# A change to a kernel

A Trainium2 kernel in Tile for eight cores. Each change is traced through the code before it is run; then its result is given, and at the end why.

## The inputs

From the reference program:

~~~python
kernel_name = 'mk_xattn_seq_d2_seqx_r2_b4c051'
~~~

The reference program's inputs, by name, type and shape, before any split over the cores:

~~~text
x: bfloat16 [4, 1024, 512]
ctx_1024: bfloat16 [4, 64, 512]
L0_xattn_Wq_s: bfloat16 [16, 512, 32]
L0_xattn_bq_s: bfloat16 [16, 32]
L0_xattn_Wk_s: bfloat16 [16, 512, 32]
L0_xattn_bk_s: bfloat16 [16, 32]
L0_xattn_Wv_s: bfloat16 [16, 512, 32]
L0_xattn_bv_s: bfloat16 [16, 32]
L0_xattn_W1: bfloat16 [512, 512]
L0_xattn_b1: bfloat16 [512]
L0_xattn_g1: bfloat16 [512]
L0_xattn_be1: bfloat16 [512]
L0_xattn_Wq_c: bfloat16 [16, 512, 32]
L0_xattn_bq_c: bfloat16 [16, 32]
L0_xattn_Wk_c: bfloat16 [16, 512, 32]
L0_xattn_bk_c: bfloat16 [16, 32]
L0_xattn_Wv_c: bfloat16 [16, 512, 32]
L0_xattn_bv_c: bfloat16 [16, 32]
L0_xattn_W2: bfloat16 [512, 512]
L0_xattn_b2: bfloat16 [512]
L0_xattn_g2: bfloat16 [512]
L0_xattn_be2: bfloat16 [512]
L0_xattn_g3: bfloat16 [512]
L0_xattn_be3: bfloat16 [512]
L0_xattn_Wf1: bfloat16 [512, 2048]
L0_xattn_bf1: bfloat16 [2048]
L0_xattn_Wf2: bfloat16 [2048, 512]
L0_xattn_bf2: bfloat16 [512]
L1_xattn_Wt: bfloat16 [512, 512]
L1_xattn_bt: bfloat16 [512]
L1_xattn_Wv: bfloat16 [512, 512]
L1_xattn_bv: bfloat16 [512]
L1_xattn_Wg: bfloat16 [512, 1024]
L1_xattn_bg: bfloat16 [512]
L1_xattn_gamma: bfloat16 [512]
L1_xattn_beta: bfloat16 [512]
~~~

## The kernel

This version passes the check below.

~~~python
import numpy as np
import ml_dtypes
from concourse import mybir, bass
from concourse.libnrt import PhysicalAddress, get_dma_mask_from_physical, logical_to_physical_core_id
F = mybir.ActivationFunctionType
A = mybir.AluOpType
AX = mybir.AxisListType
BF = mybir.dt.bfloat16
F32 = mybir.dt.float32
SC = float(np.sqrt(32.0))
def input_shard_spec():
    b = (("core_a", "core_b"), None, None)
    return {"x": b, "ctx_1024": b}
def phys_of(arm, rank):
    return logical_to_physical_core_id(arm.logical - arm.logical % 8 + rank, arm.node_id_4, trn_type="TRN2")
def xfer(arm, rank, src, dst, sem, n):
    m = get_dma_mask_from_physical(arm.pa.phys, phys_of(arm, rank))
    es = [e for e in range(16) if m >> e & 1][:n]
    assert len(es) == n
    pa = PhysicalAddress.from_phys(phys_of(arm, rank))
    return bass.RemoteDMATransfer(dma_engine_mask=sum(1 << e for e in es), srcs=[src],
                                  dsts=[bass.Dst(dst, rid=pa.rid, pnc=pa.pnc, write_sem=sem)])
def const_arrays():
    i128 = np.eye(128)
    mask = np.zeros((2, 128, 64))
    for c in range(2):
        for k in range(64):
            mask[c, k, k:] = 1
            mask[c, 64 + k, min(64, k + 1 - c):] = 1
    E = np.zeros((128, 4, 32))
    SEL = np.zeros((128, 4, 128))
    EC = np.zeros((128, 8, 128))
    for g in range(4):
        E[:, g, g] = 1
        for r in range(4):
            SEL[32 * r + g, g, 32 * r:32 * r + 32] = 1
            hp, i = divmod(r, 2)
            EC[64 * i:64 * i + 64, 2 * g + hp, 32 * r + g] = 1
            if g == 0:
                EC[64 * i:64 * i + 64, hp, 32 * r + 4:32 * r + 32] = 1
    E[:, 0, 4:] = 1
    c2 = np.concatenate([E.reshape(128, -1), SEL.reshape(128, -1), EC.reshape(128, -1)], 1)
    b = ml_dtypes.bfloat16
    return i128.astype(b), mask.astype(b), c2.astype(b)
def kernel(tc, ins, outs):
    nc = tc.nc
    out = outs[0]
    L0 = lambda n: ins["L0_xattn_" + n]
    L1 = lambda n: ins["L1_xattn_" + n]
    identd, maskd, c2d = [nc.inline_tensor(a, name=n) for a, n in zip(const_arrays(), ("identd", "maskd", "c2d"))]
    with tc.sbuf_pool(name="sb", bufs=1) as sb, tc.psum_pool(name="ps", bufs=1) as pp, \
            nc.allow_non_contiguous_dma("parameter columns"):
        KS = sb.tile([128, 2, 4, 512], BF, name="KS")
        Vb = sb.tile([128, 8, 512], BF, name="Vb")
        A8 = sb.tile([128, 8], F32, name="A8")
        every = sb.tile([128, 8, 4, 512], BF, name="every")
        shared = [KS[:, 1], Vb[64:128], A8[:, 4:8], every[:]]
        with tc.collective(replica_groups=[list(range(8))], shared_outs=shared, sems=7) as cc:
            body(tc, nc, ins, out, L0, L1, identd, maskd, c2d, sb, pp, KS, Vb, A8, every, cc)
def body(tc, nc, ins, out, L0, L1, identd, maskd, c2d, sb, pp, KS, Vb, A8, every, cc):
    V, S, T, G = nc.vector, nc.scalar, nc.tensor, nc.gpsimd
    dma = nc.sync.dma_start
    def st(shape, dt, name, tag=None, bufs=1):
        return sb.tile(shape, dt, name=name, tag=tag or name, bufs=bufs)
    def mmt(shape, dt=F32, tag="mm"):
        return pp.tile(shape, dt, name=tag, tag=tag, bufs=2)
    def mm(o, lhsT, rhs, start, stop):
        T.matmul(o, lhsT=lhsT, rhs=rhs, start=start, stop=stop, skip_group_check=True)
    def send_pair(src, dst, i, n=16):
        for arm in tc.SwitchCoreId([mybir.EngineType.Pool], n=128):
            r = arm.logical % 8
            cc.remote_dma_fused([xfer(arm, r ^ 1, src, dst, cc.sems[i].sem, n)])
        cc.wait_inc(cc.sems[i], n, acquire=[dst])
    S.preload_act_table_set("natural_log_exp_and_others")
    pid = nc.sync.partition_id()
    xt = st([128, 4, 512], BF, "xt")
    xsrc = ins["x"][0].rearrange("(t p two) c -> two p t c", p=128, two=2)[bass.ds(pid % 2, 1)].rearrange("o p t c -> p (o t) c")
    for t in range(4):
        dma(out=xt[:, t, :], in_=xsrc[:, t, :])
    ident = st([128, 128], BF, "ident")
    S.dma_start(out=ident[:], in_=identd[:, :])
    def col4(n, eng):
        a = st([128, 4], BF, n + "b")
        eng.dma_start(out=a[:], in_=L0(n).rearrange("(p j) -> p j", j=4))
        return a
    gb = {n: col4(n, S) for n in ("g1", "be1")}
    def wqkv(n, tag=None, eng=nc.sync):
        w = st([128, 16, 4, 32], BF, n, tag)
        eng.dma_start(out=w[:], in_=L0(n).rearrange("h (p j) d -> p h j d", j=4))
        return w
    def jhd(w, n, tag):
        o = st([128, 4, 512], BF, n, tag)
        for j in range(4):
            G.tensor_copy(o[:, j, :].rearrange("p (h d) -> p h d", d=32), w[:, :, j, :])
        return o
    Wk = jhd(wqkv("Wk_s", "wraw", S), "Wkt", "wA")
    Wv = wqkv("Wv_s", "wB")
    Wq = jhd(wqkv("Wq_s", "OT"), "Wqt", "wC")
    mask = st([128, 64], BF, "mask")
    dma(out=mask[:], in_=maskd[bass.ds(pid % 2, 1)].rearrange("o p c -> (o p) c"))
    NR = 40
    PR = st([NR, 128], BF, "PR")
    row = 0
    cidx = {}
    for n, src, k in (("bq_s", L0("bq_s").rearrange("h d -> (h d)"), 4), ("bq_c", L0("bq_c").rearrange("h d -> (h d)"), 4), ("bv_s", L0("bv_s").rearrange("h d -> (h d)"), 4),
                      ("bv_c", L0("bv_c").rearrange("h d -> (h d)"), 4), ("bf1", L0("bf1"), 16), ("bv", L1("bv"), 4), ("bt", L1("bt"), 4)):
        dma(out=PR[row:row + k, :], in_=src.rearrange("(g p) -> g p", p=128))
        cidx[n] = row
        row += k
    c2 = st([128, 128 + 512 + 1024], BF, "c2")
    dma(out=c2[:], in_=c2d[:, :])
    E_ = [c2[:, 32 * g:32 * g + 32] for g in range(4)]
    SEL = [c2[:, 128 + 128 * g:256 + 128 * g] for g in range(4)]
    EC = [c2[:, 640 + 128 * q:768 + 128 * q] for q in range(8)]
    for n in ("g2", "be2", "g3", "be3"):
        gb[n] = col4(n, nc.sync)
    ctx = st([64, 512], BF, "ctx")
    dma(out=ctx[:], in_=ins["ctx_1024"][0])
    Wkc = jhd(wqkv("Wk_c", "wraw"), "Wkct", "Wkct")
    Wvc = wqkv("Wv_c")
    def wfull(ap, n, k, tag=None):
        w = st([128, k, ap.shape[1]], BF, n, tag)
        dma(out=w[:], in_=ap.rearrange("(g p) n -> p g n", p=128))
        return w
    W1 = wfull(L0("W1"), "W1", 4)
    rows = st([1, 3, 512], BF, "rows")
    for i, ap in enumerate((L0("b1"), L0("b2"), L1("bg"))):
        dma(out=rows[:, i, :], in_=ap.rearrange("(o n) -> o n", o=1))
    Wt = wfull(L1("Wt"), "Wt", 4)
    Wg = wfull(L1("Wg"), "Wg", 4)
    Wf1 = st([128, 4, 2048], BF, "Wf1")
    dma(out=Wf1[:], in_=L0("Wf1").rearrange("(p j) n -> p j n", j=4))
    Wf2 = wfull(L0("Wf2"), "Wf2", 16)
    bcr = {}
    for n, ap in (("bf2", L0("bf2")), ("gamma", L1("gamma")), ("beta", L1("beta"))):
        bcr[n] = st([128, 512], BF, n + "_bc")
        dma(out=bcr[n][:], in_=ap[:].partition_broadcast(128))
    eps = st([128, 1], F32, "eps")
    V.memset(eps[:], 1e-5)
    mhalf = st([128, 1], F32, "mhalf")
    V.memset(mhalf[:], -0.5)
    one1 = st([1, 128], BF, "one1")
    V.memset(one1[:], 1.0)
    onef = st([128, 128], F32, "onef")
    G.memset(onef[:], 1.0)
    KcBD = st([128, 4, 2, 128], BF, "KcBD")
    VcBD = st([128, 4, 2, 128], BF, "VcBD")
    G.memset(KcBD[:], 0.0)
    G.memset(VcBD[:], 0.0)
    gf = {}
    for n in gb:
        gf[n] = st([128, 4], F32, n + "f")
    def stats(src):
        s6 = st([128, 6], F32, "s6", bufs=4)
        mv = st([128, 2], F32, "mv", bufs=6)
        V.bn_stats(s6[:], src)
        V.bn_aggr(mv[:], s6[:])
        return mv
    def rstd_act(mv):
        S.activation(mv[:, 1:2], mv[:, 1:2], F.Ln, bias=eps[:])
        S.activation(mv[:, 1:2], mv[:, 1:2], F.Exp, scale=-0.5)
    def ln_T(srcs, g, be, dst, evac):
        pT = mmt([128, 4, 256], BF)
        for i, src in enumerate(srcs):
            mv = stats(src)
            rstd_act(mv)
            xn = st([128, 512], BF, "xn", bufs=3)
            V.tensor_scalar(xn[:], src, mv[:, 0:1], mv[:, 1:2], op0=A.subtract, op1=A.mult)
            for j in range(4):
                T.transpose(pT[:, j, 128 * i:128 * i + 128], xn[:, j::4], ident[:])
        for j in range(4):
            if evac[j] == "v":
                V.tensor_scalar(dst[:, j, :], pT[:, j, :], g[:, j:j + 1], be[:, j:j + 1], op0=A.mult, op1=A.add)
            else:
                S.activation(dst[:, j, :], pT[:, j, :], F.Identity, scale=g[:, j:j + 1], bias=be[:, j:j + 1])
    for n in ("g1", "be1"):
        V.tensor_copy(gf[n][:], gb[n][:])
    xT1 = st([128, 4, 512], BF, "xT1")
    for h in range(2):
        ln_T([xt[:, 2 * h, :], xt[:, 2 * h + 1, :]], gf["g1"], gf["be1"], xT1[:, :, 256 * h:256 * h + 256], "vsvs")
    for g in range(4):
        ps = mmt([128, 512], tag="s")
        for j in range(4):
            mm(ps[:], Wk[:, j, 128 * g:128 * g + 128], xT1[:, j, :], j == 0, j == 3)
        (V.tensor_copy if g % 2 else S.copy)(KS[:, 0, g, :], ps[:])
    send_pair(KS[:, 0], KS[:, 1], 0)
    KT = st([128, 4, 8, 2, 64], BF, "KT")
    for sl in range(2):
        for g in range(4):
            V.tensor_copy(KT[:, g, :, sl, :], KS[:, sl, g, :].rearrange("p (k c) -> p k c", c=64))
    for t in range(4):
        ps = mmt([128, 512], tag="s")
        for j in range(4):
            mm(ps[:], xT1[:, j, 128 * t:128 * t + 128], Wv[:, :, j, :], j == 0, j == 3)
        V.tensor_copy(Vb[0:64, 2 * t, :], ps[0:64, :])
        S.copy(Vb[0:64, 2 * t + 1, :], ps[64:128, :])
    send_pair(Vb[0:64], Vb[64:128], 1)
    pcol = mmt([128, NR], BF)
    T.transpose(pcol[:], PR[:], ident[0:NR, 0:NR])
    cols = st([128, NR], F32, "cols")
    V.tensor_copy(cols[:], pcol[:])
    col = lambda n, k: cols[:, cidx[n] + k:cidx[n] + k + 1]
    QT = st([128, 4, 512], BF, "QT")
    for g in range(4):
        ps = mmt([128, 512], tag="s")
        for j in range(4):
            mm(ps[:], Wq[:, j, 128 * g:128 * g + 128], xT1[:, j, :], j == 0, j == 3)
        if g % 2:
            V.tensor_scalar(QT[:, g, :], ps[:], col("bq_s", g), None, op0=A.add)
        else:
            S.activation(QT[:, g, :], ps[:], F.Identity, bias=col("bq_s", g))
    OT = st([128, 4, 512], BF, "OT")
    def normalise(D, Ou, dst):
        Rf = st([128, 256], F32, "Rf")
        V.reciprocal(Rf[:], D)
        Rb = st([128, 256], BF, "Rb")
        V.tensor_copy(Rb[:], Rf[:])
        for gg in range(2):
            B = mmt([128, 2, 256])
            for k in range(2):
                mm(B[:, k, :], SEL[2 * gg + k], Rb[:], True, True)
            V.tensor_tensor(dst[:, 2 * gg:2 * gg + 2, :], Ou[:, 2 * gg:2 * gg + 2, :], B[:], op=A.mult)
    def attn(h):
        q0 = 256 * h
        units = [[0, 1, 3], [2]] if h == 0 else [[0, 1], [2, 3], [4, 5, 7], [6]]
        D = pp.tile([128, 256], F32, name="D", tag="D", bufs=1)
        Ou = st([128, 4, 256], BF, "Ou")
        for g in range(4):
            O = pp.tile([128, 256], F32, name="O", tag="O", bufs=1)
            for ui, u in enumerate(units):
                lay, off = [], 0
                for kb in u:
                    lo = max(q0, 64 * kb)
                    n = q0 + 256 - lo
                    lay.append((kb, lo, n, off))
                    off += n
                P = st([128, 4, 512], BF, "P", bufs=2)
                for hp in range(2):
                    Sp = pp.tile([128, 2, 512], F32, name="s", tag="s", bufs=2)
                    for kb, lo, n, of in lay:
                        for i in range(2):
                            r = 2 * hp + i
                            mm(Sp[:, i, of:of + n], KT[32 * r:32 * r + 32, g, kb].rearrange("p s c -> p (s c)"),
                               QT[32 * r:32 * r + 32, g, lo:lo + n], True, True)
                    S.activation(P[:, 2 * hp:2 * hp + 2, 0:off], Sp[:, :, 0:off], F.Exp, scale=SC)
                for kb, lo, n, of in lay:
                    if kb >= 4 * h:
                        G.tensor_tensor(P[:, :, of:of + 64], P[:, :, of:of + 64],
                                        mask[:].unsqueeze(1).to_broadcast([128, 4, 64]), op=A.mult)
                for kb, lo, n, of in lay:
                    first = kb == 0
                    last = ui == len(units) - 1 and kb == u[-1]
                    for r in range(4):
                        mm(O[32 * r:32 * r + 32, lo - q0:], Vb[:, kb, 128 * g + 32 * r:128 * g + 32 * r + 32],
                           P[:, r, of:of + n], first, last)
                    for r in range(4):
                        mm(D[32 * r:32 * r + 32, lo - q0:], E_[g], P[:, r, of:of + n], first and g == 0, last and g == 3)
            V.tensor_copy(Ou[:, g, :], O[:])
        normalise(D[:], Ou, OT[:, :, q0:q0 + 256])
    attn(0)
    ctxT = st([128, 4, 64], BF, "ctxT")
    pT = mmt([128, 4, 64], BF)
    for j in range(4):
        T.transpose(pT[:, j, :], ctx[:, j::4], ident[0:64, 0:64])
    V.tensor_copy(ctxT[:], pT[:])
    ps = mmt([128, 4, 64])
    for g in range(4):
        for j in range(4):
            mm(ps[:, g, :], Wkc[:, j, 128 * g:128 * g + 128], ctxT[:, j, :], j == 0, j == 3)
    for r in range(4):
        V.tensor_copy(KcBD[32 * r:32 * r + 32, :, r // 2, 64 * (r % 2):64 * (r % 2) + 64], ps[32 * r:32 * r + 32])
    ps = mmt([64, 4, 2, 2, 32])
    for j in range(4):
        mm(ps[:].rearrange("p a b c d -> p (a b c d)"), ctxT[:, j, :], Wvc[:, :, j, :], j == 0, j == 3)
    for hp in range(2):
        for i in range(2):
            V.tensor_copy(VcBD[64 * i:64 * i + 64, :, hp, 64 * hp + 32 * i:64 * hp + 32 * i + 32], ps[:, :, hp, i, :])
    W2 = wfull(L0("W2"), "W2", 4, "wA")
    Wqc = jhd(wqkv("Wq_c", "wraw"), "Wqct", "wB")
    for n in ("g2", "be2", "g3", "be3"):
        G.tensor_copy(gf[n][:], gb[n][:])
    colb = st([128, 12, 128], BF, "colb")
    for i, n in enumerate(("bv_s", "bv_c", "bt")):
        for g in range(4):
            G.tensor_scalar(colb[:, 4 * i + g, :], onef[:], col(n, g), None, op0=A.mult)
    bbc = st([128, 2, 512], F32, "bbc")
    for i, w in enumerate((W1, W2)):
        ps = mmt([128, 512])
        for g in range(4):
            mm(ps[:], colb[:, 4 * i + g, :], w[:, g, :], g == 0, False)
        mm(ps[:], one1[:], rows[:, i, :], False, True)
        V.tensor_copy(bbc[:, i, :], ps[:])
    R = st([128, 4, 512], F32, "R")
    for t in range(4):
        G.tensor_tensor(R[:, t, :], xt[:, t, :], bbc[:, 0, :], op=A.add)
    Wvl = wfull(L1("Wv"), "Wvl", 4, "wraw")
    s64 = st([64, 128], BF, "s64")
    G.memset(s64[:], 1.0 / 64)
    ps = mmt([128, 512])
    mm(ps[:], s64[:], ctx[:], True, True)
    pooled = st([128, 512], F32, "pooled", "cbc")
    V.tensor_copy(pooled[:], ps[:])
    vpc = st([128, 4], F32, "vpc")
    junk = st([128, 512], BF, "junk")
    for t in range(4):
        V.tensor_tensor_reduce(out=junk[:], in0=Wvl[:, t, :], in1=pooled[:], scale=1.0, scalar=0.0, op0=A.mult, op1=A.add,
                               accum_out=vpc[:, t:t + 1])
    V.tensor_tensor(vpc[:], vpc[:], cols[:, cidx["bv"]:cidx["bv"] + 4], op=A.add)
    def col_to_bc(c4, dst, scale):
        ps = mmt([128, 512])
        for t in range(4):
            dg = st([128, 128], F32, "dg", bufs=2)
            G.tensor_scalar(dg[:], ident[:], c4[:, t:t + 1], scale, op0=A.mult, op1=A.mult)
            mm(ps[:, 128 * t:128 * t + 128], onef[:], dg[:], True, True)
        V.tensor_copy(dst[:], ps[:])
    vph = st([128, 512], F32, "vph")
    col_to_bc(vpc, vph, 0.5)
    vpl = st([128, 4], F32, "vpl")
    vphi = st([128, 4], BF, "vphi")
    G.tensor_copy(vphi[:], vpc[:])
    G.tensor_tensor(vpl[:], vpc[:], vphi[:], op=A.subtract)
    vphf = st([128, 4], F32, "vphf")
    G.tensor_copy(vphf[:], vphi[:])
    vcb = st([128, 8, 128], BF, "vcb", "Ou")
    for t in range(4):
        G.tensor_scalar(vcb[:, t, :], onef[:], vphf[:, t:t + 1], None, op0=A.mult)
        G.tensor_scalar(vcb[:, 4 + t, :], onef[:], vpl[:, t:t + 1], None, op0=A.mult)
    ps = mmt([128, 512])
    for k in range(8):
        mm(ps[:], vcb[:, k, :], Wt[:, k % 4, :], k == 0, k == 7)
    u = st([128, 512], F32, "u")
    V.tensor_copy(u[:], ps[:])
    wc = st([128, 4], F32, "wc")
    for t in range(4):
        V.tensor_tensor_reduce(out=junk[:], in0=Wg[:, t, 512:1024], in1=vph[:], scale=1.0, scalar=0.0, op0=A.mult, op1=A.add,
                               accum_out=wc[:, t:t + 1])
    wbc = st([128, 512], F32, "wbc")
    col_to_bc(wc, wbc, 2.0)
    WgT = st([128, 4, 512], BF, "WgT", "Wv_c")
    for k in range(4):
        pT = mmt([128, 512], BF)
        for t in range(4):
            T.transpose(pT[:, 128 * t:128 * t + 128], Wg[:, t, 128 * k:128 * k + 128], ident[:])
        V.tensor_copy(WgT[:, k, :], pT[:])
    ps = mmt([128, 512])
    for k in range(4):
        mm(ps[:], colb[:, 8 + k, :], WgT[:, k, :], k == 0, False)
    mm(ps[:], one1[:], rows[:, 2, :], False, True)
    cbc = st([128, 512], F32, "cbc")
    V.tensor_copy(cbc[:], ps[:])
    MT = st([128, 4, 512], BF, "MT", "wC")
    for j in range(4):
        ps = mmt([128, 512])
        for k in range(4):
            mm(ps[:], Wt[:, k, j::4], WgT[:, k, :], k == 0, k == 3)
        V.tensor_copy(MT[:, j, :], ps[:])
    attn(1)
    zpre = st([128, 4, 512], F32, "zpre", "Wg")
    def post(h):
        tl = (2 * h, 2 * h + 1)
        ts = slice(256 * h, 256 * h + 256)
        for t in tl:
            ps = mmt([128, 512])
            for g in range(4):
                mm(ps[:], OT[:, g, 128 * t:128 * t + 128], W1[:, g, :], g == 0, g == 3)
            V.tensor_tensor(R[:, t, :], ps[:], R[:, t, :], op=A.add)
        xT = st([128, 4, 256], BF, "xT", bufs=2)
        ln_T([R[:, t, :] for t in tl], gf["g2"], gf["be2"], xT, "vvvv")
        for t in tl:
            G.tensor_tensor(R[:, t, :], R[:, t, :], bbc[:, 1, :], op=A.add)
        QcT = st([128, 4, 256], BF, "QcT", "QcT")
        for gg in range(2):
            ps = mmt([128, 2, 256])
            for k in range(2):
                g = 2 * gg + k
                for j in range(4):
                    mm(ps[:, k, :], Wqc[:, j, 128 * g:128 * g + 128], xT[:, j, :], j == 0, j == 3)
            for k in range(2):
                g = 2 * gg + k
                V.tensor_scalar(QcT[:, g, :], ps[:, k, :], col("bq_c", g), None, op0=A.add)
        Pc = st([128, 8, 256], BF, "Pc", "Wkct")
        for g in range(4):
            ps = mmt([128, 2, 256])
            for hp in range(2):
                mm(ps[:, hp, :], KcBD[:, g, hp, :], QcT[:, g, :], True, True)
            S.activation(Pc[:, 2 * g:2 * g + 2, :], ps[:], F.Exp, scale=SC)
        Ou = st([128, 4, 256], BF, "Ou2", "xT", 2)
        for gg in range(2):
            ps = mmt([128, 2, 256])
            for k in range(2):
                g = 2 * gg + k
                for hp in range(2):
                    mm(ps[:, k, :], VcBD[:, g, hp, :], Pc[:, 2 * g + hp, :], hp == 0, hp == 1)
            V.tensor_copy(Ou[:, 2 * gg:2 * gg + 2, :], ps[:])
        D = mmt([128, 256])
        for q in range(8):
            mm(D[:], EC[q], Pc[:, q, :], q == 0, q == 7)
        OcT = st([128, 4, 256], BF, "OcT", "QcT")
        normalise(D[:], Ou, OcT)
        for i, t in enumerate(tl):
            ps = mmt([128, 512])
            for g in range(4):
                mm(ps[:], OcT[:, g, 128 * i:128 * i + 128], W2[:, g, :], g == 0, g == 3)
            V.tensor_tensor(R[:, t, :], ps[:], R[:, t, :], op=A.add)
        xT = st([128, 4, 256], BF, "xT", bufs=2)
        ln_T([R[:, t, :] for t in tl], gf["g3"], gf["be3"], xT, "vvvv")
        for t in tl:
            G.tensor_tensor(R[:, t, :], R[:, t, :], bcr["bf2"][:], op=A.add)
        hT = KS[:].rearrange("p s g c -> p (s g c)").rearrange("p (m c) -> p m c", c=256)
        for mp in range(8):
            ps = mmt([128, 2, 256])
            for k in range(2):
                m = 2 * mp + k
                for j in range(4):
                    mm(ps[:, k, :], Wf1[:, j, 128 * m:128 * m + 128], xT[:, j, :], j == 0, j == 3)
                if (k == 0) if h == 0 else (k == 0):
                    V.tensor_scalar(hT[:, m, :], ps[:, k, :], col("bf1", m), 0.0, op0=A.add, op1=A.max)
                else:
                    S.activation(hT[:, m, :], ps[:, k, :], F.Relu, bias=col("bf1", m))
        for i, t in enumerate(tl):
            ps = mmt([128, 512], tag="s")
            for m in range(16):
                mm(ps[:], hT[:, m, 128 * i:128 * i + 128], Wf2[:, m, :], m == 0, m == 15)
            V.tensor_tensor(R[:, t, :], ps[:], R[:, t, :], op=A.add)
            V.tensor_tensor_reduce(out=junk[:], in0=R[:, t, :], in1=u[:], scale=1.0, scalar=0.0, op0=A.mult, op1=A.add,
                                   accum_out=A8[:, t:t + 1])
    def gate_pre(h):
        tl = (2 * h, 2 * h + 1)
        xT = st([128, 4, 256], BF, "xT", bufs=2)
        pT = mmt([128, 4, 256], BF)
        for i, t in enumerate(tl):
            xn = st([128, 512], BF, "xn", bufs=3)
            G.tensor_copy(xn[:], R[:, t, :])
            for j in range(4):
                T.transpose(pT[:, j, 128 * i:128 * i + 128], xn[:, j::4], ident[:])
        S.copy(xT[:], pT[:])
        for i, t in enumerate(tl):
            ps = mmt([128, 512])
            for j in range(4):
                mm(ps[:], xT[:, j, 128 * i:128 * i + 128], MT[:, j, :], j == 0, j == 3)
            V.tensor_tensor(zpre[:, t, :], ps[:], cbc[:], op=A.add)
    post(0)
    post(1)
    send_pair(A8[:, 0:4], A8[:, 4:8], 2, 4)
    gate_pre(0)
    gate_pre(1)
    S.preload_act_table_set("exp_and_others")
    mx = st([128, 1], F32, "mx")
    V.tensor_reduce(out=mx[:], in_=A8[:], op=A.max, axis=AX.X)
    identf = st([128, 128], F32, "identf")
    G.tensor_copy(identf[:], ident[:])
    p1 = mmt([1, 128])
    mm(p1[:], mx[:], identf[:], True, True)
    m1 = st([1, 1], F32, "m1")
    V.tensor_reduce(out=m1[:], in_=p1[:], op=A.max, axis=AX.X)
    p2 = mmt([128, 1])
    mm(p2[:], onef[0:1, :], m1[:], True, True)
    m2 = st([128, 1], F32, "m2")
    V.tensor_scalar(m2[:], p2[:], -2.0, None, op0=A.mult)
    e8 = st([128, 8], F32, "e8")
    es = st([128, 1], F32, "es")
    S.activation(e8[:], A8[:], F.Exp, scale=2.0, bias=m2[:], accum_out=es[:])
    p3 = mmt([128, 1])
    mm(p3[:], onef[:], es[:], True, True)
    ri = st([128, 1], F32, "ri")
    V.reciprocal(ri[:], p3[:])
    rc = st([128, 4], F32, "rc")
    V.tensor_scalar(rc[:], e8[:, 0:4], ri[:], None, op0=A.mult)
    pid0 = pid
    zz = st([128, 2, 512], F32, "zz", "xt")
    fins = st([128, 4, 512], BF, "fins", "xT1")
    for t in range(4):
        z = zz[:, t % 2]
        V.scalar_tensor_tensor(z, wbc[:], rc[:, t:t + 1], zpre[:, t, :], op0=A.mult, op1=A.add)
        S.activation(z, z, F.Tanh, scale=0.5)
        V.scalar_tensor_tensor(z, z, 1.0, vph[:], op0=A.add, op1=A.mult)
        V.scalar_tensor_tensor(R[:, t, :], z, rc[:, t:t + 1], R[:, t, :], op0=A.mult, op1=A.add)
        mv = stats(R[:, t, :])
        G.tensor_scalar(mv[:, 1:2], mv[:, 1:2], 1e-5, None, op0=A.add)
        G.tensor_tensor(mv[:, 1:2], mv[:, 1:2], mhalf[:], op=A.pow)
        fin = fins[:, t]
        V.tensor_scalar(fin, R[:, t, :], mv[:, 0:1], mv[:, 1:2], op0=A.subtract, op1=A.mult)
        V.tensor_tensor(fin, fin, bcr["gamma"][:], op=A.mult)
        V.tensor_tensor(fin, fin, bcr["beta"][:], op=A.add)
        for arm in tc.SwitchCoreId([mybir.EngineType.Pool], n=256):
            r = arm.logical % 8
            n = 16 if r < 4 else 8
            cc.remote_dma_fused([xfer(arm, 0, fin, every[:, r, t, :], cc.sems[3 + t].sem, n)])
            if r == 0:
                cc.wait_inc(cc.sems[3 + t], 16 * 4 + 8 * 4, acquire=[every[:, :, t, :]])
        ov = out.rearrange("b (t p two) c -> p t two b c", p=128, two=2)
        for c in range(2):
            dma(out=ov[:, t, c], in_=every[:, c::2, t, :], cond=pid == 0)
~~~

## The check

Each version is built for the chip and then run in the instruction-level simulator with its race detector on. The run must end, and the outputs must be finite and agree with the reference within bounds. A version can fail by a data race, a semaphore race, a deadlock, NaN or inf, wrong values, a read of memory that it has not written, or a refusal by the build. The simulator fills memory that was never written with NaN and refuses most reads of bytes that still belong to an earlier tile. Tile gives a tile its slot at its first write; tiles of one tag take their slots in the order in which the code first writes them, while other ready work may be reordered; a deadlock over slots is found when the kernel is built.

## Change 1, to the kernel above

~~~diff
--- before.py
+++ after.py
@@ -22,11 +22,10 @@
                                   dsts=[bass.Dst(dst, rid=pa.rid, pnc=pa.pnc, write_sem=sem)])
 def const_arrays():
     i128 = np.eye(128)
-    mask = np.zeros((2, 128, 64))
-    for c in range(2):
-        for k in range(64):
-            mask[c, k, k:] = 1
-            mask[c, 64 + k, min(64, k + 1 - c):] = 1
+    mask = np.zeros((3, 128, 128))
+    for k in range(128):
+        mask[0, k, k + 1:] = 1
+        mask[1:, k, k:] = 1
     E = np.zeros((128, 4, 32))
     SEL = np.zeros((128, 4, 128))
     EC = np.zeros((128, 8, 128))
@@ -51,10 +50,10 @@
     with tc.sbuf_pool(name="sb", bufs=1) as sb, tc.psum_pool(name="ps", bufs=1) as pp, \
             nc.allow_non_contiguous_dma("parameter columns"):
         KS = sb.tile([128, 2, 4, 512], BF, name="KS")
-        Vb = sb.tile([128, 8, 512], BF, name="Vb")
+        Vb = sb.tile([128, 2, 4, 512], BF, name="Vb")
         A8 = sb.tile([128, 8], F32, name="A8")
         every = sb.tile([128, 8, 4, 512], BF, name="every")
-        shared = [KS[:, 1], Vb[64:128], A8[:, 4:8], every[:]]
+        shared = [KS[:, 1], Vb[:, 1], A8[:, 4:8], every[:]]
         with tc.collective(replica_groups=[list(range(8))], shared_outs=shared, sems=7) as cc:
             body(tc, nc, ins, out, L0, L1, identd, maskd, c2d, sb, pp, KS, Vb, A8, every, cc)
 def body(tc, nc, ins, out, L0, L1, identd, maskd, c2d, sb, pp, KS, Vb, A8, every, cc):
@@ -63,7 +62,7 @@
     def st(shape, dt, name, tag=None, bufs=1):
         return sb.tile(shape, dt, name=name, tag=tag or name, bufs=bufs)
     def mmt(shape, dt=F32, tag="mm"):
-        return pp.tile(shape, dt, name=tag, tag=tag, bufs=2)
+        return pp.tile(shape, dt, name=tag, tag=tag, bufs=3 if tag == "mm" else 2)
     def mm(o, lhsT, rhs, start, stop):
         T.matmul(o, lhsT=lhsT, rhs=rhs, start=start, stop=stop, skip_group_check=True)
     def send_pair(src, dst, i, n=16):
@@ -84,29 +83,39 @@
         eng.dma_start(out=a[:], in_=L0(n).rearrange("(p j) -> p j", j=4))
         return a
     gb = {n: col4(n, S) for n in ("g1", "be1")}
-    def wqkv(n, tag=None, eng=nc.sync):
+    def wqkv(n, tag=None, gate=None):
         w = st([128, 16, 4, 32], BF, n, tag)
-        eng.dma_start(out=w[:], in_=L0(n).rearrange("h (p j) d -> p h j d", j=4))
+        if gate is not None:
+            V.tensor_copy(w[0:1, 0, 0, 0:1], gate)
+        dma(out=w[:], in_=L0(n).rearrange("h (p j) d -> p h j d", j=4))
         return w
     def jhd(w, n, tag):
         o = st([128, 4, 512], BF, n, tag)
         for j in range(4):
             G.tensor_copy(o[:, j, :].rearrange("p (h d) -> p h d", d=32), w[:, :, j, :])
         return o
-    Wk = jhd(wqkv("Wk_s", "wraw", S), "Wkt", "wA")
+    def wfull(ap, n, k, tag=None, gate=None):
+        w = st([128, k, ap.shape[1]], BF, n, tag)
+        if gate is not None:
+            V.tensor_copy(w[0:1, 0, 0:1], gate)
+        dma(out=w[:], in_=ap.rearrange("(g p) n -> p g n", p=128))
+        return w
+    Wk = jhd(wqkv("Wk_s", "wraw"), "Wkt", "wA")
     Wv = wqkv("Wv_s", "wB")
-    Wq = jhd(wqkv("Wq_s", "OT"), "Wqt", "wC")
-    mask = st([128, 64], BF, "mask")
-    dma(out=mask[:], in_=maskd[bass.ds(pid % 2, 1)].rearrange("o p c -> (o p) c"))
     NR = 40
     PR = st([NR, 128], BF, "PR")
     row = 0
     cidx = {}
-    for n, src, k in (("bq_s", L0("bq_s").rearrange("h d -> (h d)"), 4), ("bq_c", L0("bq_c").rearrange("h d -> (h d)"), 4), ("bv_s", L0("bv_s").rearrange("h d -> (h d)"), 4),
-                      ("bv_c", L0("bv_c").rearrange("h d -> (h d)"), 4), ("bf1", L0("bf1"), 16), ("bv", L1("bv"), 4), ("bt", L1("bt"), 4)):
-        dma(out=PR[row:row + k, :], in_=src.rearrange("(g p) -> g p", p=128))
+    for n, src, k in (("bq_s", L0("bq_s").rearrange("h d -> (h d)"), 4), ("bq_c", L0("bq_c").rearrange("h d -> (h d)"), 4),
+                      ("bv_s", L0("bv_s").rearrange("h d -> (h d)"), 4), ("bv_c", L0("bv_c").rearrange("h d -> (h d)"), 4),
+                      ("bf1", L0("bf1"), 16), ("bv", L1("bv"), 4), ("bt", L1("bt"), 4)):
+        nc.scalar.dma_start(out=PR[row:row + k, :], in_=src.rearrange("(g p) -> g p", p=128))
         cidx[n] = row
         row += k
+    Wq = jhd(wqkv("Wq_s", "OT"), "Wqt", "wC")
+    mask = st([128, 2, 128], BF, "mask")
+    dma(out=mask[:, 1, :], in_=maskd[bass.ds(pid % 2, 1)].rearrange("o p c -> (o p) c"))
+    dma(out=mask[:, 0, :], in_=maskd[2])
     c2 = st([128, 128 + 512 + 1024], BF, "c2")
     dma(out=c2[:], in_=c2d[:, :])
     E_ = [c2[:, 32 * g:32 * g + 32] for g in range(4)]
@@ -116,25 +125,9 @@
         gb[n] = col4(n, nc.sync)
     ctx = st([64, 512], BF, "ctx")
     dma(out=ctx[:], in_=ins["ctx_1024"][0])
-    Wkc = jhd(wqkv("Wk_c", "wraw"), "Wkct", "Wkct")
-    Wvc = wqkv("Wv_c")
-    def wfull(ap, n, k, tag=None):
-        w = st([128, k, ap.shape[1]], BF, n, tag)
-        dma(out=w[:], in_=ap.rearrange("(g p) n -> p g n", p=128))
-        return w
-    W1 = wfull(L0("W1"), "W1", 4)
     rows = st([1, 3, 512], BF, "rows")
     for i, ap in enumerate((L0("b1"), L0("b2"), L1("bg"))):
         dma(out=rows[:, i, :], in_=ap.rearrange("(o n) -> o n", o=1))
-    Wt = wfull(L1("Wt"), "Wt", 4)
-    Wg = wfull(L1("Wg"), "Wg", 4)
-    Wf1 = st([128, 4, 2048], BF, "Wf1")
-    dma(out=Wf1[:], in_=L0("Wf1").rearrange("(p j) n -> p j n", j=4))
-    Wf2 = wfull(L0("Wf2"), "Wf2", 16)
-    bcr = {}
-    for n, ap in (("bf2", L0("bf2")), ("gamma", L1("gamma")), ("beta", L1("beta"))):
-        bcr[n] = st([128, 512], BF, n + "_bc")
-        dma(out=bcr[n][:], in_=ap[:].partition_broadcast(128))
     eps = st([128, 1], F32, "eps")
     V.memset(eps[:], 1e-5)
     mhalf = st([128, 1], F32, "mhalf")
@@ -177,24 +170,23 @@
         V.tensor_copy(gf[n][:], gb[n][:])
     xT1 = st([128, 4, 512], BF, "xT1")
     for h in range(2):
-        ln_T([xt[:, 2 * h, :], xt[:, 2 * h + 1, :]], gf["g1"], gf["be1"], xT1[:, :, 256 * h:256 * h + 256], "vsvs")
+        ln_T([xt[:, 2 * h, :], xt[:, 2 * h + 1, :]], gf["g1"], gf["be1"], xT1[:, :, 256 * h:256 * h + 256], "ssss" if h == 0 else "vvvv")
     for g in range(4):
         ps = mmt([128, 512], tag="s")
         for j in range(4):
             mm(ps[:], Wk[:, j, 128 * g:128 * g + 128], xT1[:, j, :], j == 0, j == 3)
         (V.tensor_copy if g % 2 else S.copy)(KS[:, 0, g, :], ps[:])
     send_pair(KS[:, 0], KS[:, 1], 0)
-    KT = st([128, 4, 8, 2, 64], BF, "KT")
-    for sl in range(2):
-        for g in range(4):
-            V.tensor_copy(KT[:, g, :, sl, :], KS[:, sl, g, :].rearrange("p (k c) -> p k c", c=64))
+    Wkc = jhd(wqkv("Wk_c", "wraw", KS[0:1, 0, 3, 0:1]), "Wkct", "Wkct")
     for t in range(4):
         ps = mmt([128, 512], tag="s")
         for j in range(4):
             mm(ps[:], xT1[:, j, 128 * t:128 * t + 128], Wv[:, :, j, :], j == 0, j == 3)
-        V.tensor_copy(Vb[0:64, 2 * t, :], ps[0:64, :])
-        S.copy(Vb[0:64, 2 * t + 1, :], ps[64:128, :])
-    send_pair(Vb[0:64], Vb[64:128], 1)
+        (V.tensor_copy if t % 2 else S.copy)(Vb[:, 0, t, :], ps[:])
+    send_pair(Vb[:, 0], Vb[:, 1], 1)
+    late = Vb[0:1, 0, 3, 0:1]
+    Wvc = wqkv("Wv_c", None, late)
+    W1 = wfull(L0("W1"), "W1", 4, None, late)
     pcol = mmt([128, NR], BF)
     T.transpose(pcol[:], PR[:], ident[0:NR, 0:NR])
     cols = st([128, NR], F32, "cols")
@@ -222,41 +214,55 @@
             V.tensor_tensor(dst[:, 2 * gg:2 * gg + 2, :], Ou[:, 2 * gg:2 * gg + 2, :], B[:], op=A.mult)
     def attn(h):
         q0 = 256 * h
-        units = [[0, 1, 3], [2]] if h == 0 else [[0, 1], [2, 3], [4, 5, 7], [6]]
-        D = pp.tile([128, 256], F32, name="D", tag="D", bufs=1)
+        parts = [[0, 1]] if h == 0 else [[0, 1], [2, 3]]
+        OD = pp.tile([128, 2, 256], F32, name="OD", tag="OD", bufs=1)
         Ou = st([128, 4, 256], BF, "Ou")
-        for g in range(4):
-            O = pp.tile([128, 256], F32, name="O", tag="O", bufs=1)
-            for ui, u in enumerate(units):
-                lay, off = [], 0
-                for kb in u:
-                    lo = max(q0, 64 * kb)
-                    n = q0 + 256 - lo
-                    lay.append((kb, lo, n, off))
-                    off += n
-                P = st([128, 4, 512], BF, "P", bufs=2)
+        order = []
+        if h == 0:
+            order = [("s", g, 0, 0) for g in range(3)]
+            for g in range(4):
+                if g == 1:
+                    order.append(("s", 3, 0, 0))
+                order += [("s", g, 1, 0), ("v", g, 0, 0), ("v", g, 1, 0)]
+        else:
+            for g in range(4):
+                for sl in range(2):
+                    for u in range(2):
+                        order += [("s", g, sl, u), ("v", g, sl, u)]
+        Ps = {}
+        for kind, g, sl, u in order:
+            lay, off = [], 0
+            for t in parts[u]:
+                lo = max(q0, 128 * t)
+                lay.append((t, lo, q0 + 256 - lo, off))
+                off += q0 + 256 - lo
+            if kind == "s":
+                P = Ps[g, sl, u] = st([128, 4, 512], BF, "P", bufs=4)
                 for hp in range(2):
                     Sp = pp.tile([128, 2, 512], F32, name="s", tag="s", bufs=2)
-                    for kb, lo, n, of in lay:
+                    for t, lo, n, of in lay:
                         for i in range(2):
                             r = 2 * hp + i
-                            mm(Sp[:, i, of:of + n], KT[32 * r:32 * r + 32, g, kb].rearrange("p s c -> p (s c)"),
+                            mm(Sp[:, i, of:of + n], KS[32 * r:32 * r + 32, sl, g, 128 * t:128 * t + 128],
                                QT[32 * r:32 * r + 32, g, lo:lo + n], True, True)
                     S.activation(P[:, 2 * hp:2 * hp + 2, 0:off], Sp[:, :, 0:off], F.Exp, scale=SC)
-                for kb, lo, n, of in lay:
-                    if kb >= 4 * h:
-                        G.tensor_tensor(P[:, :, of:of + 64], P[:, :, of:of + 64],
-                                        mask[:].unsqueeze(1).to_broadcast([128, 4, 64]), op=A.mult)
-                for kb, lo, n, of in lay:
-                    first = kb == 0
-                    last = ui == len(units) - 1 and kb == u[-1]
-                    for r in range(4):
-                        mm(O[32 * r:32 * r + 32, lo - q0:], Vb[:, kb, 128 * g + 32 * r:128 * g + 32 * r + 32],
-                           P[:, r, of:of + n], first, last)
-                    for r in range(4):
-                        mm(D[32 * r:32 * r + 32, lo - q0:], E_[g], P[:, r, of:of + n], first and g == 0, last and g == 3)
-            V.tensor_copy(Ou[:, g, :], O[:])
-        normalise(D[:], Ou, OT[:, :, q0:q0 + 256])
+                for t, lo, n, of in lay:
+                    if t >= 2 * h:
+                        V.tensor_tensor(P[:, :, of:of + 128], P[:, :, of:of + 128],
+                                        mask[:, sl, :].unsqueeze(1).to_broadcast([128, 4, 128]), op=A.mult)
+                continue
+            P = Ps.pop((g, sl, u))
+            for t, lo, n, of in lay:
+                first = t == 0 and sl == 0
+                last = sl == 1 and t == 2 * h + 1
+                for r in range(4):
+                    mm(OD[32 * r:32 * r + 32, 0, lo - q0:], Vb[:, sl, t, 128 * g + 32 * r:128 * g + 32 * r + 32],
+                       P[:, r, of:of + n], first, last)
+                for r in range(4):
+                    mm(OD[32 * r:32 * r + 32, 1, lo - q0:], E_[g], P[:, r, of:of + n], first and g == 0, last and g == 3)
+            if last:
+                V.tensor_copy(Ou[:, g, :], OD[:, 0, :])
+        normalise(OD[:, 1, :], Ou, OT[:, :, q0:q0 + 256])
     attn(0)
     ctxT = st([128, 4, 64], BF, "ctxT")
     pT = mmt([128, 4, 64], BF)
@@ -275,25 +281,33 @@
     for hp in range(2):
         for i in range(2):
             V.tensor_copy(VcBD[64 * i:64 * i + 64, :, hp, 64 * hp + 32 * i:64 * hp + 32 * i + 32], ps[:, :, hp, i, :])
+    Wqc = jhd(wqkv("Wq_c", "wraw"), "Wqct", "wB")
     W2 = wfull(L0("W2"), "W2", 4, "wA")
-    Wqc = jhd(wqkv("Wq_c", "wraw"), "Wqct", "wB")
+    Wt = wfull(L1("Wt"), "Wt", 4)
+    Wg = wfull(L1("Wg"), "Wg", 4)
+    Wvl = wfull(L1("Wv"), "Wvl", 4, "wraw")
+    Wf1 = st([128, 4, 2048], BF, "Wf1")
+    dma(out=Wf1[:], in_=L0("Wf1").rearrange("(p j) n -> p j n", j=4))
+    Wf2 = wfull(L0("Wf2"), "Wf2", 16)
+    bcr = {}
+    for n, ap in (("bf2", L0("bf2")), ("gamma", L1("gamma")), ("beta", L1("beta"))):
+        bcr[n] = st([128, 512], BF, n + "_bc")
+        dma(out=bcr[n][:], in_=ap[:].partition_broadcast(128))
     for n in ("g2", "be2", "g3", "be3"):
         G.tensor_copy(gf[n][:], gb[n][:])
-    colb = st([128, 12, 128], BF, "colb")
-    for i, n in enumerate(("bv_s", "bv_c", "bt")):
-        for g in range(4):
-            G.tensor_scalar(colb[:, 4 * i + g, :], onef[:], col(n, g), None, op0=A.mult)
+    colh = st([128, NR], BF, "colh")
+    V.tensor_copy(colh[:], cols[:])
+    colb = lambda n, k: colh[:, cidx[n] + k:cidx[n] + k + 1].to_broadcast([128, 128])
     bbc = st([128, 2, 512], F32, "bbc")
-    for i, w in enumerate((W1, W2)):
+    for i, (n, w) in enumerate((("bv_s", W1), ("bv_c", W2))):
         ps = mmt([128, 512])
         for g in range(4):
-            mm(ps[:], colb[:, 4 * i + g, :], w[:, g, :], g == 0, False)
+            mm(ps[:], colb(n, g), w[:, g, :], g == 0, False)
         mm(ps[:], one1[:], rows[:, i, :], False, True)
         V.tensor_copy(bbc[:, i, :], ps[:])
     R = st([128, 4, 512], F32, "R")
     for t in range(4):
         G.tensor_tensor(R[:, t, :], xt[:, t, :], bbc[:, 0, :], op=A.add)
-    Wvl = wfull(L1("Wv"), "Wvl", 4, "wraw")
     s64 = st([64, 128], BF, "s64")
     G.memset(s64[:], 1.0 / 64)
     ps = mmt([128, 512])
@@ -315,19 +329,12 @@
         V.tensor_copy(dst[:], ps[:])
     vph = st([128, 512], F32, "vph")
     col_to_bc(vpc, vph, 0.5)
-    vpl = st([128, 4], F32, "vpl")
-    vphi = st([128, 4], BF, "vphi")
-    G.tensor_copy(vphi[:], vpc[:])
-    G.tensor_tensor(vpl[:], vpc[:], vphi[:], op=A.subtract)
-    vphf = st([128, 4], F32, "vphf")
-    G.tensor_copy(vphf[:], vphi[:])
-    vcb = st([128, 8, 128], BF, "vcb", "Ou")
-    for t in range(4):
-        G.tensor_scalar(vcb[:, t, :], onef[:], vphf[:, t:t + 1], None, op0=A.mult)
-        G.tensor_scalar(vcb[:, 4 + t, :], onef[:], vpl[:, t:t + 1], None, op0=A.mult)
+    vhl = st([128, 8], BF, "vhl")
+    V.tensor_copy(vhl[:, 0:4], vpc[:])
+    V.tensor_tensor(vhl[:, 4:8], vpc[:], vhl[:, 0:4], op=A.subtract)
     ps = mmt([128, 512])
     for k in range(8):
-        mm(ps[:], vcb[:, k, :], Wt[:, k % 4, :], k == 0, k == 7)
+        mm(ps[:], vhl[:, k:k + 1].to_broadcast([128, 128]), Wt[:, k % 4, :], k == 0, k == 7)
     u = st([128, 512], F32, "u")
     V.tensor_copy(u[:], ps[:])
     wc = st([128, 4], F32, "wc")
@@ -344,7 +351,7 @@
         V.tensor_copy(WgT[:, k, :], pT[:])
     ps = mmt([128, 512])
     for k in range(4):
-        mm(ps[:], colb[:, 8 + k, :], WgT[:, k, :], k == 0, False)
+        mm(ps[:], colb("bt", k), WgT[:, k, :], k == 0, False)
     mm(ps[:], one1[:], rows[:, 2, :], False, True)
     cbc = st([128, 512], F32, "cbc")
     V.tensor_copy(cbc[:], ps[:])
@@ -356,6 +363,7 @@
         V.tensor_copy(MT[:, j, :], ps[:])
     attn(1)
     zpre = st([128, 4, 512], F32, "zpre", "Wg")
+    xT3 = st([128, 2, 4, 256], BF, "xT3", "xT1")
     def post(h):
         tl = (2 * h, 2 * h + 1)
         ts = slice(256 * h, 256 * h + 256)
@@ -402,10 +410,13 @@
             for g in range(4):
                 mm(ps[:], OcT[:, g, 128 * i:128 * i + 128], W2[:, g, :], g == 0, g == 3)
             V.tensor_tensor(R[:, t, :], ps[:], R[:, t, :], op=A.add)
-        xT = st([128, 4, 256], BF, "xT", bufs=2)
+        xT = xT3[:, h]
         ln_T([R[:, t, :] for t in tl], gf["g3"], gf["be3"], xT, "vvvv")
         for t in tl:
             G.tensor_tensor(R[:, t, :], R[:, t, :], bcr["bf2"][:], op=A.add)
+    def ffn(h):
+        tl = (2 * h, 2 * h + 1)
+        xT = xT3[:, h]
         hT = KS[:].rearrange("p s g c -> p (s g c)").rearrange("p (m c) -> p m c", c=256)
         for mp in range(8):
             ps = mmt([128, 2, 256])
@@ -441,10 +452,13 @@
             V.tensor_tensor(zpre[:, t, :], ps[:], cbc[:], op=A.add)
     post(0)
     post(1)
+    ffn(0)
+    gate_pre(0)
+    ffn(1)
     send_pair(A8[:, 0:4], A8[:, 4:8], 2, 4)
-    gate_pre(0)
+    dummy = st([1, 1], F32, "dummy")
+    S.activation(dummy[:], R[0:1, 3, 0:1], F.Tanh)
     gate_pre(1)
-    S.preload_act_table_set("exp_and_others")
     mx = st([128, 1], F32, "mx")
     V.tensor_reduce(out=mx[:], in_=A8[:], op=A.max, axis=AX.X)
     identf = st([128, 128], F32, "identf")
~~~

### Trace

1. Hunks in order.
- `const_arrays`: mask becomes (3,128,128).
- `Vb` becomes [128,2,4,512]; the shared part is `Vb[:, 1]`.
- `mmt`: three buffers for tag "mm".
- `wqkv`/`wfull`: a `gate` copy on Vector before the DMA. The wide load of Wk_s moves to sync; PR loads move to the scalar queue; mask is [128,2,128].
- Late weights: Wkc, Wvc, W1, Wt, Wg, Wf1, Wf2 and bcr are loaded later.
- `ln_T` evacuation letters change; KT is removed; V goes out as full 128-row tiles.
- `attn`: rewritten over slots sl, with O and D merged in `OD` [128,2,256], one buffer, and P with four buffers.
- `colb` and `vcb` become stride-0 broadcasts of `colh` and `vhl`.
- `post` is split into `post` and `ffn`; `xT3` uses tag "xT1"; a dummy Tanh replaces a preload.

2. PSUM space. Tag "mm" takes 3 banks of 2 KiB. Tag "s" holds [128,2,512] fp32, 4 KiB, twice, so 4 banks. `OD` is 2*256*4 = 2048 bytes, exactly one bank. The sum is 8 of 8, so it fits. O and D now lie in the same bank; step 8 takes that up.

3. SBUF space. KT frees 8192 bytes and colb 3072; two more P slots cost 2*4096 = 8192, the mask grows by 384, and colh and vhl are under 100 bytes. Vb stays at 8192. There is no growth.

4. Mask meaning. Core parity c owns tokens 2i+c. `maskd[2]` goes to `mask[:, 0]` and is inclusive, right for own keys. For peer keys an even core needs 2j+1 <= 2i, so j < i, which is `mask[0, k, k + 1:]`; an odd core needs j <= i, which is `mask[1:]`. `bass.ds(pid % 2, 1)` selects 0 or 1. Both mask slots are written before use, and the values agree.

5. Gates. `V.tensor_copy(w[0:1, 0, 0, 0:1], gate)` is a [1,1] copy from `KS[0:1, 0, 3, 0:1]`, written at g=3 just before. For `late`, `Vb[0:1, 0, 3, 0:1]` is written at t=3. The DMA then overwrites the byte pair, a tracked write after write. Does any tag order turn round? "wraw" runs Wk_s, Wk_c, Wq_c, Wvl; "wB" runs Wv_s, Wqct; "wA" runs Wkt, W2; each earlier tile's readers precede in code. No cycle appears.

6. P slots, four of them, h=0. The order starts s(0,0), s(1,0), s(2,0), then s(0,1): four live. v(0,0) and v(0,1) free two. For g=1 come s(3,0) and s(1,1), with (1,0) and (2,0) still live: four again. v(1,0) and v(1,1) free two, and so on to g=3. For h=1 every s is followed at once by its v. The "s" tiles are each freed by their Exp, so no waiting ring forms.

7. Score shapes. For h=0, u=0, the tiles are t=0 with n=256 at off 0 and t=1 with n=128 at off 256, total 384 <= 512. For h=1, u=0 gives 256+256 = 512, and u=1 gives 256+128. `Sp[:, i, ...]` is one bank per i. Each score matmul starts and stops by itself, so clearing bits harms no partial sum there.

8. Do two accumulation groups stay open in the one bank of `OD`? The lines are `mm(OD[32 * r:32 * r + 32, 0, lo - q0:], ..., first, last)` and `mm(OD[32 * r:32 * r + 32, 1, lo - q0:], E_[g], ..., first and g == 0, last and g == 3)`. For each r both write quadrant r of the same bank, O in columns 0 to 255 and D in 256 to 511. The Trainium skill's PSUM page states that a first matmul clears the written-bits of the whole 2 KiB bank on the quadrants it writes, and that a later matmul without the flag overwrites where the bit is clear.

9. Run h=0, g=0. v(0,0), t=0: O r=0..3 start over columns 0 to 255. Then D r=0..3 start, since `first and g == 0`; this clears O's bits in all four quadrants. t=1: O columns 128 to 255 without start find clear bits and overwrite the t=0 sum. D columns 128 to 255 accumulate. v(0,1), t=0: O columns 0 to 127 are overwritten, 128 to 255 added. So O for g=0 has already lost key contributions.

10. g=1. v(1,0), t=0: `first` is true, so O starts and clears the bank's bits, D's among them. D's start is `first and g == 0` = False, and lo - q0 = 0, so D is written on all 256 columns with clear bits: g=0's sums are replaced by `E_[1]`.T @ P. The same happens at g=2 and g=3. Within g=3 the later D matmuls accumulate correctly.

11. What D holds at the end. `E[:, g, g] = 1`, and only `E[:, 0, 4:] = 1` fills rows 4 to 31 of a quadrant. `E_[3]` has a one only in column 3. After g=3, row 3 of each quadrant is a positive sum; rows 0, 1, 2 and 4 to 31 are exactly 0.

12. `normalise(OD[:, 1, :], ...)` runs `V.reciprocal(Rf[:], D)`: 1/0 gives inf in 31 of 32 rows. `Rb` carries inf, and `mm(B[:, k, :], SEL[2 * gg + k], Rb[:], True, True)` contracts over 128 partitions with zeros in SEL, so 0*inf gives NaN throughout B. OT, then R, then the output follow. `skip_group_check=True` sits on every matmul, so the group check is bypassed.

13. Could reordering save it? TensorE matmuls complete in program order, and the clears occur in every order that keeps each g's start. Tile's tracking orders accesses, not bits. Nothing memsets OD, and a memset would not set bits anyway.

14. Remaining places. `colh[...]` broadcast as a stationary operand is a zero step within the partition, inside the step range listed for weight loads. `vhl[:, 4:8]` subtracts the rounded half from vpc, as before. `xT3` is 2*4*256*2 = 4096 bytes, the size of xT1, first written in `post(0)` after QT's reads; `fins` follows after `ffn(1)`. `A8` is complete before send 2, which now follows `ffn(1)`. The dummy Tanh reads R, written long before. These close.

15. Weighing. The merged `OD` bank is certain on every schedule and every core, first met in `attn(0)`. O's loss alone would give finite wrong values, but the zeroed denominators lead to inf at the first reciprocal and NaN in the output. No build refusal or deadlock was found ahead of it. The forecast is inf and NaN.

Verdict before the run: it produces NaN or inf (chance of passing: 6 in 100).

### Result

The version produced NaN or inf.

~~~text
concourse.bass_interp.WorkerFailure: Worker process crashed during simulation: 1 (exit code 1), 2 (exit code 1), 3 (exit code 1), 4 (exit code 1), 5 (exit code 1), 6 (exit code 1), 7 (exit code 1), 8 (exit code 1)
Worker 1 raised bass_rust.NonfiniteError: Rf_849 has 31744 nonfinite elements, 96.875%
(The other workers' errors are in this exception's `raised`, and on stderr.)
~~~

## Trying a fix

Steps 8 to 12 found it: `Rf_849` is the reciprocal in `normalise`, and 31744 of 32768 elements is 31 of 32 rows, 96.875%. One start per `g` must serve the shared `OD` bank; the denominator must be summed over `g` outside it, keeping three "mm" buffers.

~~~diff
--- before.py
+++ after.py
@@ -218,4 +218,5 @@
         OD = pp.tile([128, 2, 256], F32, name="OD", tag="OD", bufs=1)
         Ou = st([128, 4, 256], BF, "Ou")
+        Ds = st([128, 256], F32, "Ds", "QcT")
         order = []
         if h == 0:
@@ -260,8 +261,12 @@
                        P[:, r, of:of + n], first, last)
                 for r in range(4):
-                    mm(OD[32 * r:32 * r + 32, 1, lo - q0:], E_[g], P[:, r, of:of + n], first and g == 0, last and g == 3)
+                    mm(OD[32 * r:32 * r + 32, 1, lo - q0:], E_[g], P[:, r, of:of + n], False, last)
             if last:
                 V.tensor_copy(Ou[:, g, :], OD[:, 0, :])
-        normalise(OD[:, 1, :], Ou, OT[:, :, q0:q0 + 256])
+                if g == 0:
+                    V.tensor_copy(Ds[:], OD[:, 1, :])
+                else:
+                    V.tensor_tensor(Ds[:], OD[:, 1, :], Ds[:], op=A.add)
+        normalise(Ds[:], Ou, OT[:, :, q0:q0 + 256])
     attn(0)
     ctxT = st([128, 4, 64], BF, "ctxT")
~~~

For each `g` the O start clears every quadrant; the first D matmul then overwrites all 256 columns, and later ones add to both halves. `Ds` sums four parts, so every row is positive. `Ds` borrows tag "QcT", 1024 bytes in a 2048-byte slot, and is released by the reciprocal before `post` needs it, so neither space nor slot order suffers. PSUM stays at eight banks. The remaining risk is a later fault that the early stop hid. Chance of passing: 83 in 100.

The patched version passed the check.

The run confirms that one start per `g` with the denominator summed in `Ds` is enough: the values agree with the reference; the patched version was not run on a chip. The patch cures the fault and keeps the merged `OD` and three "mm" buffers. It gives up summing D in PSUM across `g`: four Vector instructions per `attn` take its place, and each next `g` also waits for the D read. No other printed place holds one group open across another's start in its bank.

## Why change 1 failed

The deciding rule, from the Trainium skill's page on PSUM: a first matmul clears the written-bits of the whole 2 KiB bank on the quadrants it writes, and a later matmul overwrites where the bit is clear. Before the change `O` and `D` were separate tiles in separate banks.

On a chip the printed code would do harm too: the page reports this clearing measured on trn2, with wrong numbers and no error raised. The chip was not run.

The trace in hindsight. Steps 8 to 12 decided it. Step 14 is false in "R, written long before": `ffn(1)` updates `R[:, t, :]` for t=3 after `gate_pre(0)`, shortly before the dummy Tanh reads `R[0:1, 3, 0:1]`; the tracked dependency orders it all the same. The NaN in B of step 12 was not seen, since the run stopped at `Rf`. Step 9's loss in O was a second fault of the same bank; the patched version mends it by withholding D's start. Its pass also settles, for the simulator, the masks, the gates, the four P slots, the broadcast weights and `xT3`.

To carry over. When two accumulators are merged into one PSUM tile, work out whether they fall in one bank and quadrant, then list every start: each clears the other's written-bits, so a group held open across the other's starts loses its sum.
